# Compressed interaction network over gathered embeddings, then a small MLP

A Trainium2 kernel in raw Bass, and a series of changes to it. Each change is traced through the code, then its result is given.

The kernel gathers 39 embedding columns per 128-row chunk, transposes them on the tensor engine, stores them to a DRAM scratch, and reloads them as shifted and paired tiles for 32 steps of 32 rows. Layer 0 uses products made on GpSimd; layers 1 and 2 use products that the vector engine writes into an eight-slot ring, `prod`. Some groups are split: the scalar engine rounds a `high` part, the vector engine or GpSimd subtracts it to leave a `low` part, and the tensor engine multiplies both parts by split weights. Counting semaphores order the hand-overs; `start_of` and `lows_ready` compute counts for layers 1 and 2, and `slot_of` gives the ring positions. After the steps, the summed activations and the dense features pass through three matmul layers.

## The inputs

The reference program's inputs, by name, type and shape:

~~~text
dense_ctx: float32 [1024, 16]
ids: int32 [1024, 39]
tbl_0: float32 [125000, 16]
tbl_1: float32 [1000, 16]
tbl_2: float32 [1000, 16]
tbl_3: float32 [125000, 16]
tbl_4: float32 [1000, 16]
tbl_5: float32 [125000, 16]
tbl_6: float32 [12500, 16]
tbl_7: float32 [1250, 16]
tbl_8: float32 [1250, 16]
tbl_9: float32 [125000, 16]
tbl_10: float32 [1000, 16]
tbl_11: float32 [1000, 16]
tbl_12: float32 [12500, 16]
tbl_13: float32 [12500, 16]
tbl_14: float32 [12500, 16]
tbl_15: float32 [1000, 16]
tbl_16: float32 [1250, 16]
tbl_17: float32 [125000, 16]
tbl_18: float32 [1000, 16]
tbl_19: float32 [1000, 16]
tbl_20: float32 [125000, 16]
tbl_21: float32 [1000, 16]
tbl_22: float32 [125000, 16]
tbl_23: float32 [1000, 16]
tbl_24: float32 [125000, 16]
tbl_25: float32 [125000, 16]
tbl_26: float32 [12500, 16]
tbl_27: float32 [1000, 16]
tbl_28: float32 [1000, 16]
tbl_29: float32 [125000, 16]
tbl_30: float32 [1000, 16]
tbl_31: float32 [12500, 16]
tbl_32: float32 [1250, 16]
tbl_33: float32 [12500, 16]
tbl_34: float32 [125000, 16]
tbl_35: float32 [12500, 16]
tbl_36: float32 [12500, 16]
tbl_37: float32 [125000, 16]
tbl_38: float32 [125000, 16]
W_top1: float32 [272, 512]
b_top1: float32 [512]
W_top2: float32 [512, 256]
b_top2: float32 [256]
W_top3: float32 [256, 1]
L0_rec_w0: float32 [39, 39, 128]
L0_rec_w1: float32 [39, 64, 128]
L0_rec_w2: float32 [39, 64, 128]
L0_rec_b0: float32 [128]
L0_rec_b1: float32 [128]
L0_rec_b2: float32 [128]
~~~

## The kernel

This version passes the check below.

~~~python
import concourse.bass as bass
from concourse import mybir
FP32 = mybir.dt.float32
FP32R = mybir.dt.float32r
I32 = mybir.dt.int32
ALU = mybir.AluOpType
ACT = mybir.ActivationFunctionType
AX = mybir.AxisListType
B, F, D, S = 1024, 39, 16, 128
HALF = S // 2
CHUNK = 128
CHUNKS = B // CHUNK
QS = 4
SB = CHUNK // QS
N = SB * D
STEPS = CHUNKS * QS
SHIFTS = (F + 1) // 2
SLOTS = S // F
ROWS0 = SLOTS * F
TILES0 = -(-SHIFTS // SLOTS)
LAST0 = (SHIFTS - SLOTS * (TILES0 - 1)) * F
TILES = (F + 1) // 2
LASTT = (F - 2 * (TILES - 1)) * HALF
GT = 2
GROUPS = [(a, a + GT) for a in (*range(0, TILES - 2 * GT, GT), TILES - GT, TILES - 2 * GT)]
NG = len(GROUPS)
TAIL = NG - 2
SPLIT = {1: (0, 2, 3, 5, 6, TAIL), 2: (2, 4, 5, 6, TAIL)}
TWICE = {1: (0, 2, 4, 6), 2: (2, 4, 6)}
POOL_LOWS = {1: (3,), 2: (5,)}
POOL_GROUPS = [(0, 4), (4, TILES0)]
G_FIRST = 2 * NG
G_STEP = 2 * NG
K_FIRST = 2 * len(SPLIT[1])
K_STEP = len(SPLIT[1]) + len(SPLIT[2])
GATHERS = (14, 0, 12, 13)
STORE_AT = 4
POOL0_AT = (5, 9)
PAIRS = (0, 6, 12, TILES)
RELU0_AFTER = 5
RELU2_AFTER = 4
TR_AT = 1
SUM2_AT = 9
SUM01_AT = 6
RING = 8
HRING = 4
J1, J2, DENSE = 512, 256, 16
MN = 512
def rows_of(layer, tile):
    if layer == 0:
        return LAST0 if tile == TILES0 - 1 else ROWS0
    return LASTT if tile == TILES - 1 else S
def is_split(layer, t):
    if layer == 0:
        return False
    g = next(g for g, (a, b) in enumerate(GROUPS) if a <= t < b)
    return g in SPLIT[layer] and (g != TAIL or t == TILES - 1)
def tile_at(layer, t):
    before = [(l, x) for l in range(3) for x in range(TILES if l else TILES0)]
    before = before[:before.index((layer, t))]
    return sum(is_split(*x) == is_split(layer, t) for x in before)
def build(nc, dense, ids, tables, wa, wb, w1, w2, biases, wt1, bt1, wt2, bt2, wt3, ident, out):
    def sb(name, shape, dt=FP32):
        return nc.alloc_sbuf_tensor(name, shape, dt)
    sem = nc.alloc_semaphore
    x0_dram = nc.dram_tensor("x0_scratch", [STEPS, 2 * F, N], FP32).ap()
    ids_all = sb("ids_all", [CHUNK, CHUNKS, F], I32)
    ids_now = sb("ids_now", [CHUNK, F], I32)
    emb = sb("emb", [CHUNK, F * D])
    x0t = sb("x0t", [F, QS, D, SB])
    eye = sb("eye", [128, 128])
    x0_rep = sb("x0_rep", [ROWS0, N])
    x0_shift = sb("x0_shift", [ROWS0, TILES0, N])
    x0_pair = sb("x0_pair", [S, 2, TILES, N])
    direct01 = sb("direct01", [S, 2, N])
    direct2 = sb("direct2", [S, N])
    logit01 = sb("logit01", [S, B])
    logit2 = sb("logit2", [S, B])
    prod_ptr = nc.sbuf_base
    prod = sb("prod", [S, RING, GT, N])
    low = nc.alloc_sbuf_tensor_at("low", [S, RING, GT, N], FP32R, offset=prod_ptr)
    high = sb("high", [S, HRING, GT, N], FP32R)
    kinds = [is_split(l, t) for l in range(3) for t in range(TILES if l else TILES0)]
    n32, nsp = kinds.count(False), kinds.count(True)
    w_32 = sb("w_32", [S, n32, S])
    w_hi = sb("w_hi", [S, nsp, S], FP32R)
    w_lo = sb("w_lo", [S, nsp, S], FP32R)
    bias = sb("bias", [S, 3])
    bias_t1 = sb("bias_t1", [128, J1 // 128])
    bias_t2 = sb("bias_t2", [128, J2 // 128])
    w_t3 = sb("w_t3", [128, J2 // 128])
    stage = prod[:, :, :, :].rearrange("p r g n -> p (r g n)").rearrange("p (t s) -> p t s", s=S)
    STAGE = {0: 0, 1: 2 * TILES0, 2: 2 * TILES0 + TILES}
    even = x0_pair[:, 0, :, :].rearrange("p t n -> p (t n)")
    odd = x0_pair[:, 1, :, :].rearrange("p t n -> p (t n)")
    w_t1 = even[:, 0:3 * J1].rearrange("p (k j) -> p k j", k=3)
    w_t2 = even[:, 3 * J1:3 * J1 + 4 * J2].rearrange("p (k j) -> p k j", k=4)
    dense_t = even[0:DENSE, 3 * J1 + 4 * J2:3 * J1 + 4 * J2 + B]
    y_row = even[0:1, 3 * J1 + 4 * J2 + B:3 * J1 + 4 * J2 + 2 * B]
    dense_in = even[:, 3 * J1 + 4 * J2 + 2 * B:3 * J1 + 4 * J2 + 2 * B + CHUNKS * DENSE].rearrange(
        "p (c f) -> p c f", f=DENSE)
    h1 = odd[:, 0:4 * B].rearrange("p (m b) -> p m b", m=4)
    h2 = odd[:, 4 * B:6 * B].rearrange("p (m b) -> p m b", m=2)
    z_ps = {l: nc.alloc_psum_tensor(f"z{l}_ps", [S, N], FP32) for l in range(3)}
    tr_ps = [nc.alloc_psum_tensor(f"tr{i}_ps", [S, N], FP32) for i in range(2)]
    x_dup = {l: nc.alloc_psum_tensor(f"x{l}_dup", [S, N], FP32) for l in (1, 2)}
    mlp_ps = list(z_ps.values())
    MR = len(mlp_ps)
    s_ids, s_idsc, s_eye, s_dense = sem("ids_loaded"), sem("ids_copied"), sem("eye_loaded"), sem("dense_loaded")
    s_w, s_bias, s_wz = sem("weights_loaded"), sem("biases_loaded"), sem("weights_zeroed")
    s_xz = sem("x0_pads_zeroed")
    s_ws, s_wp = sem("weights_summed"), sem("weights_ready")
    s_emb = sem("emb_gathered")
    s_tr, s_trc, s_scr = sem("transposed"), sem("transposes_copied"), sem("x0_stored")
    s_shift = sem("shifts_loaded")
    s_pair = [[sem(f"pairs_loaded_{p}_{part}") for part in range(len(PAIRS) - 1)] for p in ("even", "odd")]
    s_prod0, s_used0 = sem("layer0_products_ready"), sem("layer0_products_used")
    s_prod, s_used = sem("products_ready"), sem("products_used")
    s_hi, s_lo, s_lo_pool = sem("high_ready"), sem("low_ready_dve"), sem("low_ready_pool")
    s_z = {l: sem(f"z{l}_ready") for l in range(3)}
    s_x = {1: sem("x1_ready"), 2: sem("x2_ready")}
    s_d = {l: sem(f"direct{l}_ready") for l in range(3)}
    s_sum01, s_sum2 = sem("direct01_summed"), sem("direct2_summed")
    s_wt = sem("mlp_weights_loaded")
    s_dtr, s_dtc = sem("dense_transposed"), sem("dense_copied")
    s_m, s_mr = sem("mlp_product_ready"), sem("mlp_relu_done")
    s_out = sem("y_stored")
    s_pe_note, s_pool_note = sem("transposes_begun"), sem("gathers_begun")
    s_sp_note = sem("chunk_loads_begun")
    def layers_of(c, q):
        if c is None:
            return (0, 1)
        return (2,) if q >= QS - 2 and isinstance(c, int) and c == CHUNKS - 1 else (0, 2, 1)
    def number(c, q, layer, n):
        if c is None:
            return n[1] * q
        total = 2 * n[1] + (n[1] + n[2]) * q + (n[1] + n[2]) * QS * c
        if isinstance(c, int) and c == CHUNKS - 1 and q == QS - 1:
            return total - n[1]
        return total + n[2] if layer == 1 else total
    def start_of(c, q, layer):
        return number(c, q, layer, {1: NG, 2: NG}), number(c, q, layer, {l: len(SPLIT[l]) for l in (1, 2)})
    def lows_ready(c, q, layer, g):
        by_pool = g in POOL_LOWS[layer]
        same = {l: [x for x in SPLIT[l] if (x in POOL_LOWS[l]) == by_pool] for l in (1, 2)}
        return (s_lo_pool if by_pool else s_lo,
                number(c, q, layer, {l: len(same[l]) for l in (1, 2)}) + same[layer].index(g) + 1)
    def step_of(c, q, layer):
        return q if c is None else QS * c + (q + (0 if layer == 2 else 2))
    def slot_of(c, q, layer):
        return start_of(c if c is None or layers_of(c, q) == (2,) else 0, q, layer)
    block = nc.Block()
    with block:
        @block.sync
        def _(sp):
            sp.dma_start(ids_all[:, :, :], ids.rearrange("(c p) f -> p c f", p=CHUNK)).then_inc(s_ids, 16)
            sp.dma_start(eye[:, :], ident).then_inc(s_eye, 16)
            sp.wait_ge(s_wz, 1)
            full = ROWS0 * (TILES0 - 1)
            sp.dma_start(stage[0:ROWS0, 0:TILES0 - 1, :],
                         wa[0:full, :].rearrange("(t p) s -> p t s", p=ROWS0)).then_inc(s_w, 16)
            sp.dma_start(stage[0:LAST0, TILES0 - 1, :], wa[full:full + LAST0, :]).then_inc(s_w, 16)
            sp.dma_start(stage[F:ROWS0, TILES0, :], wb[F:ROWS0, :]).then_inc(s_w, 16)
            sp.dma_start(stage[0:ROWS0, TILES0 + 1:2 * TILES0 - 1, :],
                         wb[ROWS0:full, :].rearrange("(t p) s -> p t s", p=ROWS0)).then_inc(s_w, 16)
            sp.dma_start(stage[0:LAST0, 2 * TILES0 - 1, :], wb[full:full + LAST0, :]).then_inc(s_w, 16)
            for l, w in ((1, w1), (2, w2)):
                flat = w.rearrange("h k s -> (h k) s")
                n = S * (TILES - 1)
                sp.dma_start(stage[:, STAGE[l]:STAGE[l] + TILES - 1, :],
                             flat[0:n, :].rearrange("(t p) s -> p t s", p=S)).then_inc(s_w, 16)
                sp.dma_start(stage[0:LASTT, STAGE[l] + TILES - 1, :], flat[n:n + LASTT, :]).then_inc(s_w, 16)
            def row(i, r):
                return x0_dram[i, r, :]
            def load_shifts(i):
                for j in range(SLOTS):
                    tiles = len(range(j, SHIFTS, SLOTS))
                    at = row(i, j)
                    sp.dma_start(x0_shift[j * F:(j + 1) * F, 0:tiles, :],
                                 bass.AP(at.tensor, at.offset, [[N, F], [SLOTS * N, tiles], [1, N]])).then_inc(s_shift, 16)
                    sp.dma_start(x0_rep[j * F:(j + 1) * F, :], x0_dram[i, 0:F, :]).then_inc(s_shift, 16)
            def load_pairs(i, parity):
                for part, (t0, t1) in enumerate(zip(PAIRS, PAIRS[1:])):
                    if not (isinstance(i, int) and i < 2):
                        sp.wait_ge(s_prod, G_STEP * i + (G_FIRST - 2 * G_STEP + (NG if t1 == TILES else t1 // GT)))
                    for j in range(2):
                        tiles = len(range(2 * t0 + j, min(2 * t1, F), 2))
                        at = row(i, 2 * t0 + j)
                        sp.dma_start(x0_pair[j * HALF:(j + 1) * HALF, parity, t0:t0 + tiles, :],
                                     bass.AP(at.tensor, at.offset, [[0, HALF], [2 * N, tiles], [1, N]])
                                     ).then_inc(s_pair[parity][part], 16)
            def chunk(c):
                sp.wait_ge(s_scr, 32 * (c + 1))
                sp.sem_inc(s_sp_note, 1)
                for q in range(QS):
                    i = QS * c + q
                    if not (isinstance(c, int) and i == 0):
                        sp.wait_ge(s_used0, i)
                    load_shifts(i)
                    load_pairs(i, q % 2)
            sp.wait_ge(s_xz, 1)
            chunk(0)
            with sp.Fori(1, CHUNKS) as c:
                chunk(c)
            sp.wait_ge(s_prod, start_of(CHUNKS - 1, QS - 2, 2)[0] + NG)
            sp.dma_start(dense_in, dense.rearrange("(c p) f -> p c f", p=CHUNK)).then_inc(s_dense, 16)
            sp.dma_start(w_t1[:, 0:2, :], wt1[0:2 * S, :].rearrange("(k p) j -> p k j", p=S)).then_inc(s_wt, 16)
            sp.dma_start(w_t1[0:DENSE, 2, :], wt1[2 * S:2 * S + DENSE, :]).then_inc(s_wt, 16)
            sp.dma_start(w_t2, wt2.rearrange("(k p) j -> p k j", p=128)).then_inc(s_wt, 16)
            sp.wait_ge(s_mr, 2 * 4 + 2 * 2 + 2)
            sp.dma_start(out.rearrange("b o -> o b"), y_row[:, :]).then_inc(s_out, 16)
            sp.wait_ge(s_out, 16)
        @block.gpsimd
        def _(pool):
            pool.wait_ge(s_ids, 16)
            def indices(c):
                nc.gpsimd.tensor_copy(ids_now[:, :], ids_all[:, c, :]).then_inc(s_idsc, 1)
                pool.wait_ge(s_idsc, c + 1)
                pool.sem_inc(s_pool_note, 1)
            def gather(f0, f1):
                for f in range(f0, f1):
                    pool.indirect_dma_start(emb[:, f * D:(f + 1) * D], None, tables[f][:, :],
                                            bass.IndirectOffsetOnAxis(ap=ids_now[:, f:f + 1], axis=0)).then_inc(s_emb, 16)
            def store(c):
                pool.wait_ge(s_trc, QS * (c + 1))
                for half in range(2):
                    dst = x0_dram[bass.ds(QS * c, QS), half * F:(half + 1) * F, :]
                    pool.dma_start(dst.rearrange("q f n -> f q n"),
                                   x0t[:, :, :, :].rearrange("f q d b -> f q (d b)")).then_inc(s_scr, 16)
            def products0(step, part):
                if part == 0:
                    pool.wait_ge(s_shift, 2 * SLOTS * 16 * (step + 1))
                a, b = POOL_GROUPS[part]
                nc.gpsimd.tensor_tensor(x0_shift[:, a:b, :], x0_shift[:, a:b, :],
                                        x0_rep[:, :].unsqueeze(1).to_broadcast([ROWS0, b - a, N]),
                                        ALU.mult).then_inc(s_prod0, 1)
            def low_parts(l, g, c, q):
                sg, sk = slot_of(c, q, l)
                k = SPLIT[l].index(g)
                slot = (sg + g) % RING
                pool.wait_ge(s_hi, start_of(c, q, l)[1] + k + 1)
                nc.gpsimd.tensor_tensor(low[:, slot, :, :], prod[:, slot, :, :],
                                        high[:, (sk + k) % HRING, :, :].bitcast(FP32), ALU.subtract).then_inc(s_lo_pool, 1)
            def body(c, q, f0, f1, next_step=None):
                slots = [(l, g) for l in layers_of(c, q) if l for g in range(NG)]
                for n, (l, g) in enumerate(slots):
                    if g in POOL_LOWS[l]:
                        low_parts(l, g, c, q)
                    if l == 1 and g == STORE_AT and c is not None and q == TR_AT and not (
                            isinstance(c, int) and c == CHUNKS - 1):
                        store(c + 1)
                    if l == 1 and g in POOL0_AT and next_step is not None:
                        products0(next_step, POOL0_AT.index(g))
                    gather(f0 + (f1 - f0) * n // len(slots), f0 + (f1 - f0) * (n + 1) // len(slots))
            def chunk(c):
                at = 0 if isinstance(c, int) and c == CHUNKS - 1 else F - sum(GATHERS[:2])
                for q in range(QS):
                    if isinstance(c, int) and (c == CHUNKS - 1 or c == CHUNKS - 2 and q >= 2):
                        n = 0
                    else:
                        n = GATHERS[q]
                    if q == 2:
                        at = 0
                        if n:
                            pool.wait_ge(s_tr, QS * (c + 2))
                            pool.wait_ge(s_emb, 16 * F * (c + 2))
                            indices(c + 2)
                    k = QS * c + (q + 3)
                    body(c, q, at, at + n, None if isinstance(k, int) and k >= STEPS else k)
                    at += n
            indices(0)
            gather(0, F)
            store(0)
            for part in range(len(POOL_GROUPS)):
                products0(0, part)
            body(None, 0, 0, 0, 1)
            pool.wait_ge(s_tr, QS)
            pool.wait_ge(s_emb, 16 * F)
            indices(1)
            body(None, 1, 0, F - sum(GATHERS[:2]), 2)
            with pool.Fori(0, CHUNKS - 2) as c:
                chunk(c)
            chunk(CHUNKS - 2)
            chunk(CHUNKS - 1)
        @block.tensor
        def _(pe):
            def transposes(c):
                pe.wait_ge(s_emb, 16 * F * (c + 1))
                rows = emb[:, :].rearrange("b (f d) -> b d f", d=D)
                for r in range(4):
                    if not (isinstance(c, int) and c == 0 and r < 2):
                        pe.wait_ge(s_trc, 4 * c + r - 1)
                    pe.sem_inc(s_pe_note, 1)
                    for d in range(4):
                        last = nc.tensor.transpose(tr_ps[r % 2][0:F, d * CHUNK:(d + 1) * CHUNK],
                                                   rows[:, 4 * r + d, :], eye[:, :])
                    last.then_inc(s_tr, 1)
            def layer(l, c, q, step):
                g0, k0 = start_of(c, q, l)
                sg, sk = slot_of(c, q, l)
                if l == 2:
                    pe.wait_ge(s_d[l], step + 1)
                elif not (isinstance(step, int) and step == 0):
                    pe.wait_ge(s_d[l], step)
                if l == 0:
                    for g, (a, b) in enumerate(POOL_GROUPS):
                        pe.wait_ge(s_prod0, len(POOL_GROUPS) * step + g + 1)
                        for t in range(a, b):
                            n = rows_of(l, t)
                            last = nc.tensor.matmul(z_ps[l][:, :], w_32[0:n, tile_at(l, t), :], x0_shift[0:n, t, :],
                                                    start=(t == 0), stop=(t == TILES0 - 1))
                    last.then_inc(s_used0, 1)
                    return
                k = 0
                left = sum((3 if rows_of(l, t) > HALF else 2) if is_split(l, t) else 1
                           for t in range(TILES))
                first = [True]
                def product(w, p):
                    nonlocal left
                    left -= 1
                    last = nc.tensor.matmul(z_ps[l][:, :], w, p, start=first[0], stop=(left == 0))
                    first[0] = False
                    return last
                for g, (a, b) in enumerate(GROUPS):
                    slot = (sg + g) % RING
                    if g in SPLIT[l]:
                        hslot = (sk + k) % HRING
                        if g == TAIL:
                            pe.wait_ge(s_prod, g0 + g + 1)
                            for t in range(a, b - 1):
                                product(w_32[0:rows_of(l, t), tile_at(l, t), :], prod[0:rows_of(l, t), slot, t - a, :])
                            at = tile_at(l, b - 1)
                            pe.wait_ge(s_hi, k0 + k + 1)
                            product(w_lo[0:LASTT, at, :], high[0:LASTT, hslot, 0, :])
                            pe.wait_ge(*lows_ready(c, q, l, g))
                            last = product(w_hi[:, at, :], high[:, hslot, 0, :])
                        else:
                            pe.wait_ge(s_hi, k0 + k + 1)
                            for t in range(a, b):
                                n, at = rows_of(l, t), tile_at(l, t)
                                product(w_hi[0:n, at, :], high[0:n, hslot, t - a, :])
                                product(w_lo[0:n, at, :], high[0:n, hslot, t - a, :])
                            pe.wait_ge(*lows_ready(c, q, l, g))
                            for t in range(a, b):
                                n, at = rows_of(l, t), tile_at(l, t)
                                last = product(w_hi[0:n, at, :], low[0:n, slot, t - a, :])
                        k += 1
                    else:
                        pe.wait_ge(s_prod, g0 + g + 1)
                        for t in range(a, b):
                            n, at = rows_of(l, t), tile_at(l, t)
                            last = product(w_32[0:n, at, :], prod[0:n, slot, t - a, :])
                    last.then_inc(s_used, 1)
            pe.wait_ge(s_eye, 16)
            transposes(0)
            pe.wait_ge(s_wp, 1)
            for step in range(2):
                layer(0, None, step, step)
                layer(1, None, step, step)
            def body(c, q):
                for l in layers_of(c, q):
                    layer(l, c, q, step_of(c, q, l))
                    if l == 0 and q == TR_AT and not (isinstance(c, int) and c == CHUNKS - 1):
                        transposes(c + 1)
            with pe.Fori(0, CHUNKS - 1) as c:
                for q in range(QS):
                    body(c, q)
            for q in range(QS):
                body(CHUNKS - 1, q)
            pe.wait_ge(s_dense, 16)
            for r in range(2):
                for j in range(4):
                    last = nc.tensor.transpose(tr_ps[r][0:DENSE, j * CHUNK:(j + 1) * CHUNK],
                                               dense_in[:, 4 * r + j, :], eye[:, :])
                last.then_inc(s_dtr, 1)
            pe.wait_ge(s_wt, 48)
            pe.wait_ge(s_d[2], STEPS + 1)
            pe.wait_ge(s_dtc, 2)
            pe.wait_ge(s_sum01, STEPS + 2)
            pe.wait_ge(s_sum2, STEPS + 1)
            n = 0
            for nb in range(B // MN):
                cols = slice(nb * MN, (nb + 1) * MN)
                for m in range(J1 // 128):
                    if n >= MR:
                        pe.wait_ge(s_mr, n - MR + 1)
                    ps = mlp_ps[n % MR]
                    js = slice(m * 128, (m + 1) * 128)
                    nc.tensor.matmul(ps[:, :], w_t1[:, 0, js], logit01[:, cols], start=True, stop=False)
                    nc.tensor.matmul(ps[:, :], w_t1[:, 1, js], logit2[:, cols], start=False, stop=False)
                    nc.tensor.matmul(ps[:, :], w_t1[0:DENSE, 2, js], dense_t[:, cols],
                                     start=False, stop=True).then_inc(s_m, 1)
                    n += 1
            for nb in range(B // MN):
                cols = slice(nb * MN, (nb + 1) * MN)
                pe.wait_ge(s_mr, 4 * (nb + 1))
                for m in range(J2 // 128):
                    pe.wait_ge(s_mr, n - MR + 1)
                    js = slice(m * 128, (m + 1) * 128)
                    for k in range(4):
                        last = nc.tensor.matmul(mlp_ps[n % MR][:, :], w_t2[:, k, js], h1[:, k, cols],
                                                start=(k == 0), stop=(k == 3))
                    last.then_inc(s_m, 1)
                    n += 1
            for nb in range(B // MN):
                cols = slice(nb * MN, (nb + 1) * MN)
                pe.wait_ge(s_mr, 8 + 2 * (nb + 1))
                pe.wait_ge(s_mr, n - MR + 1)
                for k in range(2):
                    last = nc.tensor.matmul(mlp_ps[n % MR][0:1, :], w_t3[:, k:k + 1], h2[:, k, cols],
                                            start=(k == 0), stop=(k == 1))
                last.then_inc(s_m, 1)
                n += 1
        @block.scalar
        def _(act):
            with nc.allow_non_contiguous_dma("one column of biases"):
                for l in range(3):
                    act.dma_start(bias[:, l:l + 1], biases[l].unsqueeze(1)).then_inc(s_bias, 16)
                act.dma_start(bias_t1[:, :], bt1.rearrange("(m p) -> p m", p=128)).then_inc(s_bias, 16)
                act.dma_start(bias_t2[:, :], bt2.rearrange("(m p) -> p m", p=128)).then_inc(s_bias, 16)
                act.dma_start(w_t3[:, :], wt3.rearrange("(m p) o -> p (m o)", p=128)).then_inc(s_bias, 16)
            def copy_transposes(c):
                if not (isinstance(c, int) and c == 0):
                    act.wait_ge(s_scr, 32 * c)
                for r in range(4):
                    act.wait_ge(s_tr, 4 * c + r + 1)
                    nc.scalar.copy(x0t[:, :, 4 * r:4 * r + 4, :],
                                   tr_ps[r % 2][0:F, :].rearrange("f (d q b) -> f q d b", d=4, q=QS)).then_inc(s_trc, 1)
            def round_high(l, g, c, q):
                g0, k0 = start_of(c, q, l)
                sg, sk = slot_of(c, q, l)
                k = SPLIT[l].index(g)
                a, b = GROUPS[g]
                n = S
                act.wait_ge(s_prod, g0 + g + 1)
                if not (c is None and sk + k < HRING):
                    act.wait_ge(s_used, g0 + g - groups_back(c, q, l, g, HRING) + 1)
                if g == TAIL:
                    nc.scalar.copy(high[0:LASTT, (sk + k) % HRING, 0, :],
                                   prod[0:LASTT, (sg + g) % RING, b - 1 - a, :]).then_inc(s_hi, 1)
                else:
                    nc.scalar.copy(high[0:n, (sk + k) % HRING, 0:b - a, :],
                                   prod[0:n, (sg + g) % RING, 0:b - a, :]).then_inc(s_hi, 1)
            def groups_back(c, q, l, g, back):
                before = (1,) * q if c is None else (1, 2) if q == QS - 1 and layers_of(c, q) == (2,) else (1,)
                order = [(y, x) for y in before + layers_of(c, q) if y for x in range(NG)]
                here = at = max(n for n, x in enumerate(order) if x == (l, g))
                while back:
                    at -= 1
                    back -= order[at][1] in SPLIT[order[at][0]]
                assert at >= 0
                return here - at
            def relus(l, step, parity, groups=None):
                if l == 0:
                    act.wait_ge(s_used0, step + 1)
                else:
                    act.wait_ge(s_used, groups)
                first = isinstance(step, int) and step == 0
                if l < 2:
                    if not first:
                        act.wait_ge(s_prod, NG if l == 0 and isinstance(step, int) and step == 1
                                    else G_STEP * step + (G_FIRST + (-2 * G_STEP if l == 0 else NG - G_STEP)))
                    nc.scalar.activation(x_dup[l + 1][0:HALF, :], z_ps[l][0:HALF, :], ACT.Relu, bias=bias[0:HALF, l:l + 1])
                    nc.scalar.activation(x_dup[l + 1][HALF:S, :], z_ps[l][0:HALF, :], ACT.Relu,
                                         bias=bias[0:HALF, l:l + 1]).then_inc(s_x[l + 1], 1)
                    act.wait_ge(s_sum01, step + 1)
                    nc.scalar.activation(direct01[l * HALF:(l + 1) * HALF, parity, :], z_ps[l][HALF:S, :], ACT.Relu,
                                         bias=bias[HALF:S, l:l + 1]).then_inc(s_d[l], 1)
                else:
                    act.wait_ge(s_sum2, step + 1)
                    nc.scalar.activation(direct2[:, :], z_ps[l][:, :], ACT.Relu, bias=bias[:, l:l + 1]).then_inc(s_d[l], 1)
            act.wait_ge(s_bias, 96)
            copy_transposes(0)
            relus(0, 0, 0)
            for g in SPLIT[1]:
                round_high(1, g, None, 0)
            relus(1, 0, 0, NG)
            relus(0, 1, 1)
            for g in SPLIT[1]:
                round_high(1, g, None, 1)
            def body(c, q):
                start = start_of(c, q, 2)[0]
                layers = layers_of(c, q)
                for g in range(NG):
                    if g == RELU0_AFTER and 0 in layers:
                        relus(0, QS * c + (q + 2), q % 2)
                        if q == TR_AT and not (isinstance(c, int) and c == CHUNKS - 1):
                            copy_transposes(c + 1)
                    if g in SPLIT[2]:
                        round_high(2, g, c, q)
                if 1 in layers or q == QS - 2:
                    relus(1, QS * c + (q + 1), (q + 1) % 2, start)
                for g in range(NG if 1 in layers else 0):
                    if g == RELU2_AFTER:
                        relus(2, QS * c + q, q % 2, start + NG)
                    if g in SPLIT[1]:
                        round_high(1, g, c, q)
                if 1 not in layers:
                    relus(2, QS * c + q, q % 2, start + NG)
            with act.Fori(0, CHUNKS - 1) as c:
                for q in range(QS):
                    body(c, q)
            for q in range(QS):
                body(CHUNKS - 1, q)
            act.wait_ge(s_prod, start_of(CHUNKS - 1, QS - 2, 2)[0] + NG)
            for r in range(2):
                act.wait_ge(s_dtr, r + 1)
                nc.scalar.copy(dense_t[:, r * MN:(r + 1) * MN], tr_ps[r][0:DENSE, :]).then_inc(s_dtc, 1)
            n = 0
            for dst, b_col, m_tiles in ((h1, bias_t1, 4), (h2, bias_t2, 2)):
                for nb in range(B // MN):
                    for m in range(m_tiles):
                        act.wait_ge(s_m, n + 1)
                        nc.scalar.activation(dst[:, m, nb * MN:(nb + 1) * MN], mlp_ps[n % MR][:, :], ACT.Relu,
                                             bias=b_col[:, m:m + 1]).then_inc(s_mr, 1)
                        n += 1
            for nb in range(B // MN):
                act.wait_ge(s_m, n + 1)
                nc.scalar.copy(y_row[:, nb * MN:(nb + 1) * MN], mlp_ps[n % MR][0:1, :]).then_inc(s_mr, 1)
                n += 1
        @block.vector
        def _(dve):
            for t in (TILES0 - 1, TILES0):
                nc.vector.memset(stage[:, t, :], 0.0)
            nc.vector.memset(stage[:, 2 * TILES0 - 1, :], 0.0).then_inc(s_sum2, 1)
            nc.vector.memset(stage[:, STAGE[1] + TILES - 1, :], 0.0).then_inc(s_d[2], 1)
            nc.vector.memset(stage[:, STAGE[2] + TILES - 1, :], 0.0).then_inc(s_wz, 1)
            nc.vector.memset(x0_shift[:, TILES0 - 1, :], 0.0).then_inc(s_sum01, 2)
            nc.vector.memset(x0_pair[HALF:S, :, TILES - 1, :], 0.0).then_inc(s_xz, 1)
            dve.wait_ge(s_w, 9 * 16)
            nc.vector.tensor_tensor(stage[0:ROWS0, 0:TILES0, :], stage[0:ROWS0, 0:TILES0, :],
                                    stage[0:ROWS0, TILES0:2 * TILES0, :], ALU.add).then_inc(s_ws, 1)
            dve.wait_ge(s_ws, 1)
            def weights_of(split):
                for l in range(3):
                    n = ROWS0 if l == 0 else S
                    for t in range(TILES if l else TILES0):
                        if is_split(l, t) == split:
                            yield stage[0:n, STAGE[l] + t, :], (slice(0, n), tile_at(l, t))
            for raw, at in weights_of(False):
                nc.vector.tensor_copy(w_32[at], raw)
            for raw, at in weights_of(True):
                last = nc.vector.tensor_copy(w_hi[at], raw)
            last.then_inc(s_ws, 1)
            dve.wait_ge(s_ws, 2)
            for raw, at in weights_of(True):
                last = nc.vector.tensor_tensor(w_lo[at], raw, w_hi[at].bitcast(FP32), ALU.subtract)
            last.then_inc(s_ws, 1)
            dve.wait_ge(s_ws, 3)
            for l in (1, 2):
                at = tile_at(l, TILES - 1)
                last = nc.vector.tensor_copy(w_hi[HALF:S, at, :], w_hi[0:HALF, at, :])
            last.then_inc(s_wp, 1)
            dve.wait_ge(s_wp, 1)
            ring = prod[:, :, :, :].rearrange("p r g n -> p (r g) n")
            def products(l, g, groups, c, q, step, parity):
                g0, _ = start_of(c, q, l)
                sg, _ = slot_of(c, q, l)
                a, b = GROUPS[g][0], GROUPS[g + groups - 1][1]
                if not (c is None and g0 + g + groups <= RING):
                    dve.wait_ge(s_used, g0 + g + groups - RING)
                slot = (sg + g) % RING
                if g == 0:
                    dve.wait_ge(s_x[l], step + 1)
                for part, first_tile in enumerate(PAIRS[:-1]):
                    if l == 1 and a <= first_tile < b:
                        dve.wait_ge(s_pair[parity][part], 16 * (step + 2 - parity))
                nc.vector.tensor_tensor(ring[:, slot * GT:slot * GT + b - a, :], x0_pair[:, parity, a:b, :],
                                        x_dup[l][:, :].unsqueeze(1).to_broadcast([S, b - a, N]),
                                        ALU.mult).then_inc(s_prod, groups)
            def low_parts(l, g, c, q):
                _, k0 = start_of(c, q, l)
                sg, sk = slot_of(c, q, l)
                k = SPLIT[l].index(g)
                a, b = GROUPS[g]
                n = S
                slot = (sg + g) % RING
                dve.wait_ge(s_hi, k0 + k + 1)
                if g == TAIL:
                    hs = (sk + k) % HRING
                    nc.vector.tensor_tensor(high[HALF:S, hs, 0, :], prod[0:LASTT, slot, b - 1 - a, :],
                                            high[0:LASTT, hs, 0, :].bitcast(FP32), ALU.subtract).then_inc(s_lo, 1)
                    return
                nc.vector.tensor_tensor(low[0:n, slot, 0:b - a, :], prod[0:n, slot, 0:b - a, :],
                                        high[0:n, (sk + k) % HRING, 0:b - a, :].bitcast(FP32), ALU.subtract).then_inc(s_lo, 1)
            def sum_direct(l, src, dst, step, count):
                dve.wait_ge(s_d[l], step + (2 if l == 2 else 1))
                nc.vector.tensor_reduce(dst[:, bass.ds(SB * step, SB)], src.rearrange("p (d b) -> p b d", d=D),
                                        AX.X, ALU.add).then_inc(count, 1)
            def flow(layers, c, q):
                due = []
                for l in layers:
                    if l == 0:
                        continue
                    step, parity = step_of(c, q, l), q % 2
                    g = 0
                    while g < NG:
                        groups = 2 if g in TWICE[l] else 1
                        products(l, g, groups, c, q, step, parity)
                        for at in due:
                            low_parts(*at, c, q)
                        due = [(l, x) for x in range(g, g + groups) if x in SPLIT[l] and x not in POOL_LOWS[l]]
                        g += groups
                        if l == 2 and g == SUM01_AT:
                            sum_direct(1, direct01[:, parity, :], logit01, step, s_sum01)
                        if l == 1 and g == SUM2_AT and c is not None:
                            sum_direct(2, direct2[:, :], logit2, step - 2, s_sum2)
                        if layers == (2,) and q == QS - 1 and g == SUM2_AT:
                            sum_direct(2, direct2[:, :], logit2, step - 1, s_sum2)
                if layers == (2,) and q == QS - 1:
                    sum_direct(2, direct2[:, :], logit2, step, s_sum2)
            flow((0, 1), None, 0)
            flow((0, 1), None, 1)
            def body(c, q):
                flow(layers_of(c, q), c, q)
            with dve.Fori(0, CHUNKS - 1) as c:
                for q in range(QS):
                    body(c, q)
            for q in range(QS):
                body(CHUNKS - 1, q)
def kernel(dense_ctx, ids, W_top1, b_top1, W_top2, b_top2, W_top3,
           L0_rec_w0, L0_rec_w1, L0_rec_w2, L0_rec_b0, L0_rec_b1, L0_rec_b2, **tables):
    import numpy as np
    import concourse.bacc as bacc
    from concourse.bass_utils import run_bass_kernel_spmd
    nc = bacc.Bacc("TRN2", target_bir_lowering=False, num_devices=1)
    arrays = {}
    def given(name, a):
        arrays[name] = np.ascontiguousarray(a)
        return nc.dram_tensor(name, arrays[name].shape, mybir.dt.from_np(arrays[name].dtype), kind="ExternalInput").ap()
    h = np.tile(np.arange(F), SHIFTS)
    k = (h + np.repeat(np.arange(SHIFTS), F)) % F
    w0 = np.asarray(L0_rec_w0)
    args = [given("dense_ctx", dense_ctx), given("ids", ids), [given(f"tbl_{f}", tables[f"tbl_{f}"]) for f in range(F)],
            given("w0_hk", w0[h, k]), given("w0_kh", w0[k, h]), given("w1", L0_rec_w1), given("w2", L0_rec_w2),
            [given("b0", L0_rec_b0), given("b1", L0_rec_b1), given("b2", L0_rec_b2)],
            given("w_top1", W_top1), given("b_top1", b_top1), given("w_top2", W_top2), given("b_top2", b_top2),
            given("w_top3", W_top3), given("identity", np.eye(128, dtype=np.float32))]
    out = nc.dram_tensor("y", (B, 1), FP32, kind="ExternalOutput").ap()
    build(nc, *args, out)
    r = run_bass_kernel_spmd(nc, [arrays], core_ids=[0])
    return r.results[0]["y"]
~~~

## The check

Each version is built for the chip and then run in the instruction-level simulator with its race detector on. The run must end, and the outputs must be finite and agree with the reference within bounds. A version can fail by a data race (a PSUM bank conflict among them), a semaphore race, a deadlock, NaN or inf, wrong values, a read of memory that it has not written, or a refusal by the build. The simulator fills memory that was never written with NaN and refuses most reads of bytes that still belong to an earlier tile.

## Change 1, to the kernel above

~~~diff
--- before.py
+++ after.py
@@ -340,7 +340,7 @@
                                 n, at = rows_of(l, t), tile_at(l, t)
                                 product(w_hi[0:n, at, :], high[0:n, hslot, t - a, :])
                                 product(w_lo[0:n, at, :], high[0:n, hslot, t - a, :])
-                            pe.wait_ge(*lows_ready(c, q, l, g))
+                            pe.wait_ge(s_lo, k0 + k + 1)
                             for t in range(a, b):
                                 n, at = rows_of(l, t), tile_at(l, t)
                                 last = product(w_hi[0:n, at, :], low[0:n, slot, t - a, :])
~~~

The tensor engine's wait before the `low` matmuls of each non-`TAIL` split group becomes `s_lo` at `k0 + k + 1`, in place of the semaphore and count from `lows_ready`. Two things are to be checked: whether `s_lo` can reach `k0 + k + 1` from the increments made before that wait must end, and whether the `low` slots of `POOL_LOWS` groups are written before the matmuls read them.

In prologue step 0 `k0` is 0, so split groups 0, 2 and 3 now wait for `s_lo` at 1, 2 and 3. The vector engine skips group 3 (`x not in POOL_LOWS[l]`), so its first three increments are for groups 0, 2 and 5. Group 5's subtraction follows the products of groups 6 and 7, which fit in `RING = 8` without an `s_used` wait, so group 3's wait ends. Later the counts fail too: step 1's group 6 asks for 11, only 10 exist, and the next needs `s_used` at 18 against 16. That wait lies a step further on.

For group 3, GpSimd's `low_parts` waits for `s_hi` at 3, writes `low` slot 3 and increments `s_lo_pool`. The tensor engine reads slot 3 after `s_hi` at 3, raised by ACT, and `s_lo` at 3, raised by DVE. Its earlier `s_prod0` waits cover GpSimd's work only through `products0`, issued before that subtraction. Engines synchronize only through semaphores (the Trainium skill, "Trainium Architecture — The Big Picture"), so GpSimd's write and this read are unordered: a data race.

Verdict: it fails with a data race.

Result: the version failed with a data race.

~~~text
RaceCondition: Single-core race (core 0)
READ(low_49) without proper synchronization with prior op WRITE(low_49) which is Pool instruction #50, but this READ is only synchronized with Pool instructions through #49.
Prior Instruction I-492 :  PL TensorTensor wait:S[high_ready]>=3 out=[dt.float32r@low_49_set+3072:[[8192, 128], [1, 1024]]] in=[dt.float32@prod_set+3072:[[8192, 128], [1, 1024]], dt.float32@high_set+2048:[[4096, 128], [1, 1024]]] op=AluOpType.subtract  update:S[low_ready_pool]++1
Current Instruction I-952 :  PE Matmult wait:S[low_ready_dve]>=3 out=[dt.float32@z1_ps_set:[[512, 128], [1, 512]]] in=[dt.float32r@low_49_set+3072:[[8192, 128], [1, 512]], dt.float32r@w_hi_set+512:[[2560, 128], [1, 128]]] start_tensor_calc=False stop_tensor_calc=False tile_size=(128, 128) tile_position=(0, 0) 
~~~

## Change 2, to the kernel above

~~~diff
--- before.py
+++ after.py
@@ -332,7 +332,7 @@
                             at = tile_at(l, b - 1)
                             pe.wait_ge(s_hi, k0 + k + 1)
                             product(w_lo[0:LASTT, at, :], high[0:LASTT, hslot, 0, :])
-                            pe.wait_ge(*lows_ready(c, q, l, g))
+                            pe.wait_ge(s_lo, k0 + k + 1)
                             last = product(w_hi[:, at, :], high[:, hslot, 0, :])
                         else:
                             pe.wait_ge(s_hi, k0 + k + 1)
~~~

The tensor engine's wait before the `TAIL` group's last matmul becomes `s_lo` at `k0 + k + 1`, in place of the pair returned by `lows_ready`. Two things are to be checked: whether `high[HALF:S]` is written by the vector engine's `low_parts` before that matmul reads it, and whether `s_lo` reaches `k0 + k + 1` without any increment that itself depends on that matmul.

In prologue step 0 the vector engine's `low_parts` runs for groups 0, 2, 5, 6 and 8, because group 3 is in `POOL_LOWS[1]`. The `TAIL` group is 8, so its write of `high[HALF:S, hs, 0, :]` carries the fifth `s_lo` increment. With `k0` 0 and `k` 5 the new wait asks for 6. The vector queue is strict FIFO (the Trainium skill, "PSUM — Partial Sum Buffer"), so a count of 6 includes that write, and the read would be ordered.

The sixth increment belongs to step 1's `low_parts` for group 0. Ahead of it on the vector engine stands step 1's first `products`, which waits for `s_x[1]` at 2. The second `s_x[1]` increment is in `relus(0, 1, 1)`, which ACT reaches only after `relus(1, 0, 0, NG)` has seen `s_used` at 10. The tensor engine has retired groups 0 to 7, so `s_used` is 8, and the ninth increment is attached to the very matmul held back by `s_lo`. PE waits for DVE, DVE for ACT and ACT for PE: a deadlock.

Verdict: it deadlocks.

Result: the version deadlocked.

~~~text
DeadlockException: Deadlock detected!
simulate(): machine quiescent with 19 timeline(s) still parked — deadlock:
  Core 0: PE waits for DVE, DVE waits for ACT, ACT waits for PE.
  The program has branches, so an instruction said to be still to come may never run.
  Core 0: PE is stuck at I-981 (Matmult, kernel.py:321): low_ready_dve (Sem126) is 5 and must be >= 6. DVE I-3037 (TensorTensor, kernel.py:584) would add 1, but comes 4 instructions after I-3031, where DVE is stuck; 66 more instructions would add to it.
  Core 0: DVE is stuck at I-3031 (EventSemaphore, just before kernel.py:568): x1_ready (Sem131) is 1 and must be >= 2. ACT I-2355 (Activation, kernel.py:464) would add 1, but comes 5 instru
~~~

## Change 3, to the kernel above

~~~diff
--- before.py
+++ after.py
@@ -33,13 +33,14 @@
 G_STEP = 2 * NG
 K_FIRST = 2 * len(SPLIT[1])
 K_STEP = len(SPLIT[1]) + len(SPLIT[2])
-GATHERS = (14, 0, 12, 13)
+GATHERS = (4, 12, 12, 11)
+FIRST_GATHERS = (9, 20)
 STORE_AT = 4
 POOL0_AT = (5, 9)
 PAIRS = (0, 6, 12, TILES)
 RELU0_AFTER = 5
 RELU2_AFTER = 4
-TR_AT = 1
+TR_AT = 0
 SUM2_AT = 9
 SUM01_AT = 6
 RING = 8
@@ -253,31 +254,35 @@
                         products0(next_step, POOL0_AT.index(g))
                     gather(f0 + (f1 - f0) * n // len(slots), f0 + (f1 - f0) * (n + 1) // len(slots))
             def chunk(c):
-                at = 0 if isinstance(c, int) and c == CHUNKS - 1 else F - sum(GATHERS[:2])
+                at = 0 if isinstance(c, int) and c == CHUNKS - 1 else F - sum(GATHERS[:TR_AT + 1])
                 for q in range(QS):
-                    if isinstance(c, int) and (c == CHUNKS - 1 or c == CHUNKS - 2 and q >= 2):
+                    if isinstance(c, int) and (c == CHUNKS - 1 or c == CHUNKS - 2 and q > TR_AT):
                         n = 0
                     else:
                         n = GATHERS[q]
-                    if q == 2:
+                    if q == TR_AT + 1:
                         at = 0
                         if n:
                             pool.wait_ge(s_tr, QS * (c + 2))
                             pool.wait_ge(s_emb, 16 * F * (c + 2))
                             indices(c + 2)
+                    if q == TR_AT:
+                        gather(at, at + n)
+                        at, n = at + n, 0
                     k = QS * c + (q + 3)
                     body(c, q, at, at + n, None if isinstance(k, int) and k >= STEPS else k)
                     at += n
             indices(0)
             gather(0, F)
             store(0)
-            for part in range(len(POOL_GROUPS)):
-                products0(0, part)
-            body(None, 0, 0, 0, 1)
             pool.wait_ge(s_tr, QS)
             pool.wait_ge(s_emb, 16 * F)
             indices(1)
-            body(None, 1, 0, F - sum(GATHERS[:2]), 2)
+            gather(0, FIRST_GATHERS[0])
+            for part in range(len(POOL_GROUPS)):
+                products0(0, part)
+            body(None, 0, *FIRST_GATHERS, 1)
+            body(None, 1, FIRST_GATHERS[1], F - sum(GATHERS[:TR_AT + 1]), 2)
             with pool.Fori(0, CHUNKS - 2) as c:
                 chunk(c)
             chunk(CHUNKS - 2)
~~~

The change moves the transposes and store of the next chunk to step 0 of each chunk, and redistributes the gathers, issuing step `TR_AT`'s share ahead of `body`. Two things are to be checked: whether the gather ranges fill all `F` columns of `emb` exactly once per chunk, and whether `transposes(c + 1)`, `copy_transposes(c + 1)` and `store(c + 1)` can all complete without a cycle of waits.

Chunk 1's columns 0–8 come from `gather(0, FIRST_GATHERS[0])`, 9–19 and 20–34 from the two prologue bodies, since `F - sum(GATHERS[:TR_AT + 1])` is 35. In `chunk(c)`, step 0 gathers 35–38 for chunk `c + 1`; steps 1, 2 and 3 gather 0–11, 12–23 and 24–34 for chunk `c + 2`, after `s_tr` at 4(c+2) and `s_emb` at 624(c+2). `chunk(6)` adds only 35–38 and `chunk(7)` nothing. Each column is filled once per chunk.

At step 0 the tensor engine finishes layer 0 and enters `transposes(c + 1)`, needing `s_emb` at 624(c+2). GpSimd issues `gather(at, at + n)` before `body`, so that count owes nothing to layer 2. ACT's copies follow `round_high` for layer 2's groups 2 and 4 and `relus(0, ...)`. The products and `sum_direct(1, ...)` behind these need `s_used` no higher than `g0 - 2`, already reached, and `s_scr` at 32(c+1) comes from the earlier `store(c)`. Transposes and copies alternate, `s_trc` reaches 4(c+2), and `store(c + 1)` at layer 1's group 4 proceeds.

Verdict: it passes the check.

Result: the version passed the check.
